# A change to a kernel

A Trainium2 kernel in raw Bass. Each change is traced through the code before it is run; then its result is given, and at the end why.

## The inputs

From the reference program:

~~~python
kernel_name = 'mk_flamingo_gated_d1_seqx_r2_ab2b24'
~~~

The reference program's inputs, by name, type and shape:

~~~text
x: float32 [4, 1024, 512]
ctx_1024: float32 [4, 1024, 512]
mask_BxS2_ik0: int32 [4, 1024]
g_xattn: float32 [1]
g_ffn: float32 [1]
L0_xattn_Wq: float32 [512, 512]
L0_xattn_bq: float32 [512]
L0_xattn_Wk: float32 [512, 512]
L0_xattn_bk: float32 [512]
L0_xattn_Wv: float32 [512, 512]
L0_xattn_bv: float32 [512]
L0_xattn_Wo: float32 [512, 512]
L0_xattn_bo: float32 [512]
L0_ffn_W1: float32 [2048, 512]
L0_ffn_b1: float32 [2048]
L0_ffn_W2: float32 [512, 2048]
L0_ffn_b2: float32 [512]
~~~

## The kernel

This version passes the check below. Parts that the changes do not touch are left out, as marked.

~~~python
from contextlib import ExitStack
import concourse.bass as bass
from concourse import mybir
F32 = mybir.dt.float32
F16 = mybir.dt.float16
BF16 = mybir.dt.bfloat16
I32 = mybir.dt.int32
ALU = mybir.AluOpType
ACT = mybir.ActivationFunctionType
AX = mybir.AxisListType
RMAX = bass.bass_isa.ReduceOp.max
P = 128
B, S, D, H, DK, F = 4, 1024, 512, 16, 32, 2048
TOK = B * S
# ... lines 15 to 17 left out
GH = P // DK
GROUPS = B * H // GH
KT = S // P
KEPT = 16
IN_SPACE, IN_RING = 3, 11
# ... lines 23 to 31 left out
def hold(eng, semaphore, value, passed):
    eng.wait_ge(semaphore, value)
    eng.sem_inc(passed, 1)
# ... lines 35 to 39 left out
def stage_project(nc, d, k):
    with ExitStack() as ctx:
        sb = lambda n, s, t: ctx.enter_context(nc.sbuf_tensor(n, s, t))
        sem = lambda n: ctx.enter_context(nc.semaphore(n))
# ... lines 44 to 68 left out
        RING = 6
        pj = [ctx.enter_context(nc.psum_tensor(f"proj{i}", [P, HALF], F32)) for i in range(RING)]
# ... lines 71 to 76 left out
        projected, evacuated = sem("projected"), sem("evacuated")
# ... lines 78 to 147 left out
        def _(pool):
            pool.sem_inc(cl_ready, 2)
            pool.sem_inc(ch_ready, 1)
# ... lines 151 to 157 left out
            for i, g in enumerate((d["g_xattn"], d["g_ffn"])):
# ... lines 159 to 169 left out
            pool.sem_inc(consts_done, 1)
# ... lines 171 to 182 left out
            pool.sem_inc(fill_done, 1)
            pool.wait_ge(rows_in, 16 * len(rows))
            pool.wait_ge(cl_ready, 3)
            def parts(b, s):
                n = 2 * b + s
                pool.wait_ge(c_loaded[s], 16 * (b + 1))
                hold(pool, projected, OUT * n + 8, pool_passed)
# ... lines 190 to 196 left out
            for g in range(GROUPS // B):
                of = d["key_rows"].rearrange("(b g) r s -> g b r s", b=B)[g]
                row = lambda i, n: key_rows[:, i].rearrange("b (o s) -> b o s", o=1).to_broadcast([B, n, S])
# ... lines 200 to 207 left out
        def _(pe):
            pe.sem_inc(projected, 2 * OUT)
            pe.sem_inc(turned, 2 * DC)
            def product(n, j, lh, ll, rh, rl):
                pe.wait_ge(evacuated, OUT * n + j + 1 + OUT - RING)
                for c in range(DC):
                    for part, (a, w) in enumerate(((lh, rh), (lh, rl), (ll, rh))):
                        last = nc.tensor.matmul(pj[j % RING][:], a(c), w(c), start=(c == 0 and part == 0),
                                                stop=(c == DC - 1 and part == 2))
                last.then_inc(projected, 1)
# ... lines 218 to 224 left out
            with pe.Fori(0, B) as b:
                for s in range(2):
                    n = 2 * b + s
                    pe.wait_ge(cl_ready, n + 3)
                    for e in range(4):
                        sl = slice(e * P, e * P + P)
                        product(n, e, lambda c: k.wh[:, 0, c, sl], lambda c: k.wl[:, 0, c, sl],
                                lambda c: ch[:, s, c], lambda c: cl[:, s, c])
                    pe.wait_ge(lo_done, 2)
                    for t in range(4):
                        sl = slice(t * P, t * P + P)
                        product(n, 4 + t, lambda c: ch[:, s, c, sl], lambda c: cl[:, s, c, sl],
# ... lines 237 to 244 left out
                    for e in range(4):
                        sl = slice(e * P, e * P + P)
                        product(n, 8 + e, lambda c: k.wh[:, 2, c, sl], lambda c: k.wl[:, 2, c, sl],
                                lambda c: xh[:, c], lambda c: xl[:, c])
        @block.scalar
        def _(act):
            act.sem_inc(evacuated, OUT)
            for s in range(2):
                act.sem_inc(stored[s], 16 * STORES)
# ... lines 254 to 261 left out
            def chunk(b, s, last, head=False):
                n = 2 * b + s
                for e in range(4):
                    if head and e == 3:
                        deviation(0)
                    act.wait_ge(projected, OUT * (n + 2) + e + 1)
                    act.wait_ge(km_ready, 4 * n + e + 1)
                    nc.scalar.activation(kf[:, e], pj[e % RING][:], ACT.Identity, scale=1 / W_UP,
                                         bias=k.bk[:, e:e + 1]).then_inc(evacuated, 1)
                def high(c):
                    act.wait_ge(turned, DC * (n + 2) + c + 1)
                    if c == 0:
                        act.wait_ge(projected, OUT * (n + 1) + OUT)
                    nc.scalar.copy(xh[:, c], tp[c % 2][:]).then_inc(xh_ready, 1)
                for t in range(4):
                    act.wait_ge(projected, OUT * (n + 2) + 5 + t)
# ... lines 278 to 281 left out
                    nc.scalar.activation(vf[:, s, t], pj[(4 + t) % RING][:], ACT.Copy, scale=1 / W_UP).then_inc(evacuated, 1)
# ... lines 283 to 299 left out
                for e in range(4):
                    act.wait_ge(projected, OUT * (n + 2) + 9 + e)
                    act.wait_ge(q_lo, 4 * n + e + 1)
                    nc.scalar.activation(qf[:, e], pj[(8 + e) % RING][:], ACT.Identity, scale=1 / W_UP,
# ... lines 304 to 319 left out
        def _(dve):
            dve.sem_inc(xn_ready, 8)
            dve.sem_inc(w_topped, 2)
            dve.sem_inc(keep_ready, 2)
            dve.sem_inc(xl_ready, DC)
            dve.sem_inc(km_ready, 4)
            dve.sem_inc(k_lo, 4)
            dve.sem_inc(rstd_ready, 1)
            dve.sem_inc(q_lo, 4)
# ... lines 329 to 415 left out
def load_stacks(sp, d, k, q, ks, t, loaded):
    part = lambda name: d[name].rearrange("t (h p) s -> t p h s", p=DK)[t]
    for i, name in enumerate(("QH", "QH", "QL")):
        sp.dma_start(q[i * DK:(i + 1) * DK], part(name)).then_inc(loaded, 16)
    for i, name in enumerate(("KH", "KL", "KH")):
        sp.dma_start(ks[i * DK:(i + 1) * DK], part(name)).then_inc(loaded, 16)
# ... lines 422 to 424 left out
def stage_attend(nc, d, k):
    with ExitStack() as ctx:
        out = OutputBuffers(nc, ctx, k)
        sb = lambda n, s, t: ctx.enter_context(nc.sbuf_tensor(n, s, t))
        sem = lambda n: ctx.enter_context(nc.semaphore(n))
        KP = KT // 2
        STEPS = 2 * KP
        SU = STEPS * GH
        MU = GH * S // P
        RING = 3
        NB = 3
# ... lines 436 to 439 left out
        v = [sb(f"v{i}", [P, KT, P], F32) for i in range(NB)]
# ... lines 441 to 443 left out
        xt = sb("max_rows", [P, S], F16)
# ... lines 445 to 451 left out
        ring = [ctx.enter_context(nc.psum_tensor(f"ring{i}", [P, 2, HALF], F32)) for i in range(RING)]
        oacc = ctx.enter_context(nc.psum_tensor("o_acc", [P, HALF], F32))
        dacc = ctx.enter_context(nc.psum_tensor("sum_acc", [P, HALF], F32))
        banks = [r[:, j] for r in ring for j in range(2)] + [oacc[:], dacc[:]]
        loaded = [sem(f"group_loaded{i}") for i in range(NB)]
        rows_landed = [sem(f"max_rows_landed{i}") for i in range(2)]
        x_loaded = [sem(f"x_ahead_loaded{i}") for i in range(2)]
        scores_done, exp_done, pair_done = sem("scores_done"), sem("exp_done"), sem("pair_summed")
        max_scored, max_done = sem("max_scored"), sem("max_done")
        e_ready, x_turned, xt_copied = sem("minus_max_ready"), sem("minus_max_turned"), sem("max_rows_copied")
        pv_done, o_summed, o_taken, sums_taken = sem("pv_done"), sem("o_summed"), sem("o_taken"), sem("sums_taken")
# ... lines 463 to 471 left out
        def units(step):
            count, out = {"S": 0, "M": 0, "V": 0}, []
            for kind in STEP:
                i = count[kind]
                count[kind] += 1
                if kind == "S":
                    out.append(("S", GH * step + i))
# ... lines 479 to 488 left out
        FULL = [u for s in range(STEPS) for u in units(s)]
        RINGED = [u for u in FULL if u[0] != "V"]
        PREPARE = [("M", i) for i in range(MU // 2)] + [("X", 0)] + [("M", i) for i in range(MU // 2, AHEAD)]
        FROM = -len(PREPARE) % RING
        assert len(RINGED) % RING == 0 and OWN <= GH * TURN_OWN and OWN + MU // 2 <= GH * TURN_NEXT
# ... lines 494 to 497 left out
        def steps(eng, body):
            for t in range(GROUPS):
                body(t, t // NB, t % NB, t == 0, t < GROUPS - 1)
        @block.sync
        def _(sp):
            def load(t, buf):
                if t >= 2:
                    sp.wait_ge(scores_done, SU * t)
                if t == 0:
                    sp.sem_inc(loaded[0], 16 * STACK_LOADS)
                else:
                    load_stacks(sp, d, k, qs[buf], ks[buf], t, loaded[buf])
                if t >= 2:
                    sp.wait_ge(pv_done, STEPS * (t - 1) + 2)
# ... lines 512 to 517 left out
            def body(t, u, buf, first, prepare):
                if t + 2 < GROUPS:
                    load(t + 2, (buf + 2) % NB)
# ... lines 521 to 523 left out
                if prepare:
                    max_rows(t + 1, (buf + 1) % NB, 0)
                else:
                    for s in range(2):
                        sp.wait_ge(o_stored[s], 32 * (GROUPS // B + 1))
# ... lines 529 to 543 left out
            store(GROUPS - 1, 1)
            out.sync(nc, sp, d, k, o_stored)
        @block.tensor
        def _(pe):
            def after(kind, i, t):
                if kind == "S":
                    pe.wait_ge(exp_done, SU * (t + 1) + i + 1)
# ... lines 551 to 558 left out
            def maximum(slot, i, buf):
                h, q = head_and_tile(i)
                for j in range(2):
                    for c in range(0, P, DK):
                        last = nc.tensor.matmul(ring[slot][c:c + DK, j], qs[buf][:, h, q * P + c:q * P + c + DK],
                                                ks[buf][:, h, j * HALF:(j + 1) * HALF], tile_position=(0, c), start=True, stop=True)
                last.then_inc(max_scored, 1)
            def turn(slot, x, t):
                pe.wait_ge(e_ready, 2 * t + x + 1)
                for j in range(4):
                    for c in range(0, P, DK):
                        last = nc.tensor.matmul(ring[slot][c:c + DK, 0, j * P:(j + 1) * P], k.extra[:, 4 * x + j, c:c + DK], k.id16[:],
                                                tile_position=(0, c), start=True, stop=True)
                last.then_inc(x_turned, 1)
            def product(s, part, t, buf):
                hf, kp = divmod(s, KP)
                if part < 2:
                    kt = 2 * kp + part
                    if part == 0:
                        pe.wait_ge(exp_done, SU * (t + 1) + GH * (s + 1))
                        if kp == 0:
                            pe.wait_ge(o_taken, 2 * t + hf)
                    for h in range(GH):
                        last = nc.tensor.matmul(oacc[h * DK:(h + 1) * DK], v[buf][:, kt, h * DK:(h + 1) * DK], prob[:, s % 2, h, part],
                                                tile_position=(0, h * DK), start=(kt == 0), stop=(kt == KT - 1))
                    if kt == KT - 1:
                        last.then_inc(o_summed, 1)
                else:
                    pe.wait_ge(pair_done, SU * t + GH * (s + 1))
                    if kp == 0:
                        pe.wait_ge(sums_taken, 2 * t + hf)
                    for h in range(GH):
                        last = nc.tensor.matmul(dacc[h * DK:(h + 1) * DK], k.ones[:], pair[:, s % 2, h],
                                                tile_position=(0, h * DK), start=(kp == 0), stop=(kp == KP - 1))
                    last.then_inc(pv_done, 1)
            def body(t, u, buf, first, prepare):
                at = 0
                seen = [(kind, i, t - 1) for kind, i in (PREPARE if first else RINGED)[-RING:]]
                for kind, i in FULL:
                    if kind == "V":
                        s, part = i
                        if s >= 0:
                            product(s, part, t, buf)
                        elif not first:
                            product(STEPS - 1, part, t - 1, (buf - 1) % NB)
                        continue
                    if kind in "MX" and not prepare:
                        continue
                    after(*seen[-RING])
                    slot = at % RING
                    seen.append((kind, i, t))
                    at += 1
                    if kind == "S":
                        s, h = divmod(i, GH)
                        hf, kp = divmod(s, KP)
                        if kp == 0 and h == 0:
                            pe.wait_ge(rows_landed[hf], 16 * GH * (t + 2))
                        for j in range(2):
                            kt = 2 * kp + j
                            for c in range(0, P, DK):
                                last = nc.tensor.matmul(ring[slot][c:c + DK, j], ks[buf][:, h, kt * P + c:kt * P + c + DK],
                                                        qs[buf][:, h, hf * HALF:(hf + 1) * HALF], tile_position=(0, c), start=True, stop=True)
                        last.then_inc(scores_done, 1)
                    elif kind == "M":
                        if i == 0:
                            pe.wait_ge(loaded[(buf + 1) % NB], 16 * LOADS * (u + 1 + (buf + 1) // NB))
                        maximum(slot, i, (buf + 1) % NB)
                    elif kind == "N":
                        maximum(slot, i, buf)
                    else:
                        turn(slot, i, t + (kind == "X"))
            pe.sem_inc(pv_done, STEPS + 2)
            pe.sem_inc(scores_done, 2 * SU)
            pe.wait_ge(k.group0_loaded, 16 * STACK_LOADS)
            for n, (kind, i) in enumerate(PREPARE):
                if n >= RING:
                    before, j = PREPARE[n - RING]
                    pe.wait_ge(max_done if before == "M" else xt_copied, j + 1)
                if kind == "M":
                    maximum((n + FROM) % RING, i, 0)
                else:
# ... lines 640 to 649 stand in the diff
                for i in range(SU):
                    s, h = divmod(i, GH)
                    pool.wait_ge(exp_done, SU * (t + 1) + i + 1)
                    nc.gpsimd.tensor_tensor(pair[:, s % 2, h], prob[:, s % 2, h, 0], prob[:, s % 2, h, 1], ALU.add).then_inc(pair_done, 1)
            out.weight_maximum(nc, pool)
            for i in range(2):
                pool.wait_ge(x_loaded[i], 16)
                add_output_bias(nc, k, i)
            steps(pool, body)
            out.gpsimd(nc, pool, k)
        @block.scalar
        def _(act):
            def copy_rows(slot, x, t):
                act.wait_ge(rows_landed[x], 16 * GH * (t + 1))
                act.wait_ge(x_turned, 2 * (t + 1) + x + 1)
                nc.scalar.copy(xt[:, x * HALF:(x + 1) * HALF], ring[slot][:, 0]).then_inc(xt_copied, 1)
            def minus_max(half, t):
                act.wait_ge(max_done, MU * t + (half + 1) * MU // 2)
                act.wait_ge(x_turned, 2 * t + half + 1)
                tiles = slice(half * KT // 2, (half + 1) * KT // 2)
                ex = k.extra[:].rearrange("p q (h r) -> p h r q", r=XR)
                nc.scalar.activation(ex[:, :, 0, tiles], mraw[:, half * MU // 2:(half + 1) * MU // 2].rearrange("p (h q) -> p h q", h=GH),
                                     ACT.Copy, scale=-1 / MAX_ROW).then_inc(e_ready, 1)
            def take_out(hf, t):
                n = 2 * t + hf
                act.wait_ge(on_ready, n + 1)
                act.wait_ge(o_summed, n + 1)
                nc.scalar.copy(osum[:], oacc[:]).then_inc(o_taken, 1)
            def high(hf, t):
                n = 2 * t + hf
                bias = k.bv[:, t:t + 1]
                act.wait_ge(on_ready, n + 2)
                act.wait_ge(o_stored[hf], 32 * (t + 1))
                nc.scalar.activation(oh[:, hf], on[:], ACT.Identity, bias=bias).then_inc(oh_ready, 1)
            def body(t, u, buf, first, prepare):
                at = 0
                for kind, i in FULL:
                    if kind == "V" or (kind in "MX" and not prepare):
                        continue
                    slot = at % RING
                    at += 1
                    if kind == "S":
                        s, h = divmod(i, GH)
                        if h == 0:
                            act.wait_ge(pv_done, STEPS * (t + 1) + s + 1)
                        if t == 2 and s < 2 and h == 1:
                            out.load_w(act, d, 0, s)
                        act.wait_ge(scores_done, SU * (t + 2) + i + 1)
                        nc.scalar.activation(prob[:, s % 2, h], ring[slot][:], ACT.Exp, scale=SM_SCALE).then_inc(exp_done, 1)
                        if (s, h) == (TURN_OWN - 1, 3):
                            minus_max(1, t)
                        if (s, h) == (TURN_NEXT - 1, 3) and prepare:
                            minus_max(0, t + 1)
                        if (s, h) == (KP, 3):
                            take_out(0, t)
                        if (s, h) == (0, 3) and not first:
                            take_out(1, t - 1)
                        if (s, h) == (KP + 3, 0):
                            high(0, t)
                        if (s, h) == (3, 0) and not first:
                            high(1, t - 1)
                    elif kind in "XY":
                        copy_rows(slot, i, t + (kind == "X"))
            act.sem_inc(exp_done, SU)
            for x in range(2):
                act.sem_inc(rows_landed[x], 16 * GH)
            for n, (kind, i) in enumerate(PREPARE):
                if kind == "X":
                    minus_max(i, 0)
                    copy_rows((n + FROM) % RING, i, 0)
            steps(act, body)
            take_out(1, GROUPS - 1)
            high(1, GROUPS - 1)
            out.scalar(nc, act, d, k)
        @block.vector
        def _(dve):
            def maximum(slot, i, t):
                half, at = divmod(i, MU // 2)
                dve.wait_ge(max_scored, MU * t + i + 1)
                if at == 0 and t > 0:
                    dve.wait_ge(e_ready, 2 * t + half - 1)
                nc.vector.tensor_reduce(mraw[:, i:i + 1], ring[slot][:], AX.XY, ALU.max).then_inc(max_done, 1)
            def sums_out(hf, t):
                n = 2 * t + hf
                dve.wait_ge(pv_done, STEPS + 2 + STEPS * t + (hf + 1) * KP)
                nc.vector.transpose(sums[:].rearrange("p b j -> p (b j)"), dacc[:]).then_inc(sums_taken, 1)
            def invert(hf, t):
                n = 2 * t + hf
                dve.wait_ge(sums_taken, n + 1)
# ... lines 739 to 744 left out
            def normalize(hf, t):
                n = 2 * t + hf
                dve.wait_ge(rec_ready, n + 1)
                dve.wait_ge(o_taken, n + 1)
                dve.wait_ge(oh_ready, n)
                nc.vector.tensor_tensor(on[:], osum[:], rec[:], ALU.mult).then_inc(on_ready, 1)
            def low(part, hf, t):
                cols = slice(part * HALF // 2, (part + 1) * HALF // 2)
# ... lines 753 to 760 left out
            def body(t, u, buf, first, prepare):
                at = 0
                if t == 2:
                    out.weight_scales(nc, dve, k)
                for s in range(STEPS):
                    m = 0
                    for kind, i in units(s):
                        if kind == "V":
                            continue
                        if kind in "MX" and not prepare:
                            m += kind == "M"
                        else:
                            slot = at % RING
                            at += 1
                            if kind == "N":
                                maximum(slot, i, t)
                            elif kind == "M":
                                maximum(slot, i, t + 1)
                            m += kind in "MN"
                        if kind in "MN" and (s % KP, m - 1) in AFTER:
                            piece = AFTER[s % KP, m - 1]
                            if s >= KP:
                                piece(0, t)
                            elif not first:
                                piece(1, t - 1)
            nc.vector.tensor_reduce(out.w_max[:], k.w_top[:], AX.X, ALU.max).then_inc(out.w_max_ready, 1)
            dve.sem_inc(out.x2_ready, 8)
            dve.sem_inc(x_turned, 2)
            dve.sem_inc(on_ready, 1)
            for hf in range(2):
                dve.sem_inc(o_stored[hf], 32)
            for n, (kind, i) in enumerate(PREPARE):
                if kind == "M":
                    maximum((n + FROM) % RING, i, 0)
            steps(dve, body)
            for piece in (sums_out, invert, spread, normalize, low_first, low_second):
                piece(1, GROUPS - 1)
            out.vector(nc, dve, k, banks)
def load_x(eng, d, k, b, s, loaded):
    eng.dma_start(k.xb[s], d["x"][b].rearrange("(h t p) e -> h p t e", h=2, p=P)[s]).then_inc(loaded, 16)
def add_output_bias(nc, k, s):
    return nc.gpsimd.tensor_tensor(k.xb[s], k.xb[s], k.bo[:].rearrange("p (o e) -> p o e", o=1).to_broadcast([P, 4, D]), ALU.add)
class OutputBuffers:
    def __init__(self, nc, ctx, k):
        sb = lambda n, s, t: ctx.enter_context(nc.sbuf_tensor(n, s, t))
        sem = lambda n: ctx.enter_context(nc.semaphore(n))
        TILES = TOK // P
        self.oh, self.ol = k.wh[:, 0:GH // 2], k.wl[:, 0:GH // 2]
        self.w = sb("ffn_w_in", [P, 2, F], F32)
        self.w_max, self.w_all, self.w_inv = sb("w_max", [P, 2], F32), sb("w_max_all", [P, 2], F32), sb("w_inverse", [P, 2], F32)
        self.stats = sb("ln2_stats", [P, 4, 6], F32)
        self.mv = sb("ln2_mean_var", [P, TILES, 2], F32)
        self.ext = sb("x2_row_extrema", [P, 2, TILES], F32)
        self.std = sb("ln2_std", [P, TILES], F32)
        self.spare = sb("table_spare", [P, 1], F32)
        self.o_in, self.x_loaded, self.w_loaded = ([sem(f"{n}{i}") for i in range(2)] for n in ("o_loaded", "x_again_loaded", "ffn_w_loaded"))
        self.xb_ready, self.projected, self.x2_ready, self.x2_topped = sem("x_bias_ready"), sem("out_projected"), sem("x2_ready"), sem("x2_topped")
        self.stats_done, self.aggr_done, self.std_ready = sem("stats2_done"), sem("aggr2_done"), sem("std2_ready")
        self.w_max_ready, self.w_all_ready, self.w_step = sem("w_max_ready"), sem("w_max_all_ready"), sem("w_scale_step")
        self.w_inv_ready, self.w_clipped, self.w_rounded, self.w_done = sem("w_inverse_ready"), sem("w_clipped"), sem("w_rounded"), sem("w_integers_ready")
        self.end_step = sem("ln2_step")
        self.sums = sb("ln2_sums", [P, TILES], F32)
        self.through = ctx.enter_context(nc.sbuf_tensor("ln2_passed_through", [P, 2, D], BF16))
        self.summed, self.mean_ready, self.squared = sem("ln2_summed"), sem("ln2_mean_ready"), sem("ln2_squared")
    def load_o(self, sp, d, b, s):
        cols = slice(s * HALF, (s + 1) * HALF)
        groups = lambda name: d[name].rearrange("(b g) p t -> b p g t", g=GH)[b]
        sp.dma_start(self.oh[:, s], groups("OH")[:, :, cols]).then_inc(self.o_in[s], 16)
        sp.dma_start(self.ol[:, s], groups("OL")[:, :, cols]).then_inc(self.o_in[s], 16)
    def load_w(self, act, d, b, s):
        w = self.w[:, s] if s == 0 else self.w[:, s].rearrange("p (c e) -> p c e", e=D)
        act.dma_start(w, ffn_piece(d, b, s)).then_inc(self.w_loaded[s], 16)
    def sync(self, nc, sp, d, k, o_stored):
        for b in range(1, B):
            for s in range(2):
                n = 2 * b + s
                sp.wait_ge(o_stored[s], 32 * (GROUPS // B * (b + 1) + 1))
                sp.wait_ge(self.projected, 4 * (n + 1))
                self.load_o(sp, d, b, s)
                sp.wait_ge(self.x2_ready, 4 * (n + 1))
                load_x(sp, d, k, b, s, self.x_loaded[s])
    def weight_maximum(self, nc, pool):
        pool.wait_ge(self.w_max_ready, 1)
        nc.gpsimd.partition_all_reduce(self.w_all[:], self.w_max[:], P, bass.bass_isa.ReduceOp.max).then_inc(self.w_all_ready, 1)
    def gpsimd(self, nc, pool, k):
        def clip_w(b, s):
            pool.wait_ge(self.w_rounded, 2 * b + s + 1)
            nc.gpsimd.tensor_scalar(self.w[:, s], self.w[:, s], MAGIC + 127.0, MAGIC - 127.0, ALU.min, ALU.max).then_inc(self.w_clipped, 1)
        def bias_x(n):
            pool.wait_ge(self.x_loaded[n % 2], 16 * (n // 2))
            add_output_bias(nc, k, n % 2).then_inc(self.xb_ready, 1)
        pool.sem_inc(self.xb_ready, 2)
        for b, chunks in enumerate(((2,), (3,), (4, 5), (6, 7))):
            for s in range(2):
# ... lines 855 to 867 stand in the diff
                    for g in range(GH):
                        a, al = self.oh[:, s, g, t * P:(t + 1) * P], self.ol[:, s, g, t * P:(t + 1) * P]
                        for part, (l, r) in enumerate(((a, k.wh), (a, k.wl), (al, k.wh))):
# ... lines 871 to 876 stand in the diff
        out = k.w_int[:].rearrange("p i (b n) -> p i b n", b=B)
        nc.scalar.activation(self.spare[:], k.eps[:], ACT.Sqrt)
        act.wait_ge(self.w_inv_ready, 1)
        for b, chunks in enumerate(((0, 1), (2, 3), (4,), (5, 6))):
            for s in range(2):
                act.wait_ge(self.w_loaded[s], 16 * (b + 1))
                nc.scalar.activation(self.w[:, s], self.w[:, s], ACT.Identity, scale=self.w_inv[:, s:s + 1], bias=k.magic[:, 0:1]).then_inc(self.w_rounded, 1)
            for s in range(2):
                act.wait_ge(self.w_clipped, 2 * b + s + 1)
                nc.scalar.activation(out[:, s, b], self.w[:, s], ACT.Identity, bias=k.minus_magic[:, 0:1]).then_inc(self.w_done, 1)
                if b + 1 < B:
                    act.wait_ge(self.w_done, 2 * b + s + 1)
                    self.load_w(act, d, b + 1, s)
            for n in chunks:
                self.first_statistics(nc, act, k, n)
        var = self.mv[:].rearrange("p (n t) m -> p n t m", t=4)
        std = self.std[:].rearrange("p (n t) -> p n t", t=4)
        def deviation(first, last):
            many = self.summed_tiles(first)
            act.wait_ge(self.squared, self.tiles_before(last))
            nc.scalar.activation(std[:, first:last, 0:many], var[:, first:last, 0:many, 1], ACT.Sqrt, scale=1.0 / D, bias=k.eps[:, 0:1]).then_inc(self.std_ready, 1)
            act.wait_ge(self.aggr_done, 4 * last - self.tiles_before(last))
            nc.scalar.activation(std[:, first:last, many:4], var[:, first:last, many:4, 1], ACT.Sqrt, bias=k.eps[:, 0:1]).then_inc(self.std_ready, 1)
        deviation(0, self.LATE)
        self.first_statistics(nc, act, k, 2 * B - 1)
        deviation(self.LATE, 2 * B)
        nc.scalar.activation(self.spare[:], k.eps[:], ACT.Gelu)
    LATE = 2 * B - 2
    def summed_tiles(self, n):
        return 3 if n >= self.LATE else 2
    def tiles_before(self, n):
        return sum(self.summed_tiles(i) for i in range(n))
    def first_statistics(self, nc, act, k, n):
        done = self.tiles_before(n)
        groups = [(0, 1), (2,)] if n >= self.LATE else [(0, 1)]
        if n == 2 * B - 1:
            groups = [(0,), (1,), (2,)]
        for tiles in groups:
            for t in tiles:
                act.wait_ge(self.x2_ready, 4 * (n + 2) + t + 1)
                act.wait_ge(self.squared, done + tiles[0])
                nc.scalar.activation(self.through[:, t % 2], k.x2[:, 4 * n + t], ACT.Copy, accum_out=self.sums[:, 4 * n + t:4 * n + t + 1]).then_inc(self.summed, 1)
            for t in tiles:
                act.wait_ge(self.summed, done + t + 1)
                nc.scalar.activation(self.mv[:, 4 * n + t, 0:1], self.sums[:, 4 * n + t:4 * n + t + 1], ACT.Copy, scale=1.0 / D).then_inc(self.mean_ready, 1)
            for t in tiles:
                act.wait_ge(self.mean_ready, done + t + 1)
                nc.scalar.activation(self.through[:, t % 2], k.x2[:, 4 * n + t], ACT.Square, scale=-1.0, bias=self.mv[:, 4 * n + t, 0:1],
                                     accum_out=self.mv[:, 4 * n + t, 1:2]).then_inc(self.squared, 1)
    def weight_scales(self, nc, dve, k):
        dve.wait_ge(self.w_all_ready, 1)
        nc.vector.tensor_scalar(k.w_scale[:], self.w_all[:], 1 / 127.0, 1e-8, ALU.mult, ALU.max).then_inc(self.w_step, 1)
        dve.wait_ge(self.w_step, 1)
        nc.vector.reciprocal(self.w_inv[:], k.w_scale[:]).then_inc(self.w_inv_ready, 1)
    def vector(self, nc, dve, k, banks):
        stats, mv, ext, std = self.stats, self.mv, self.ext, self.std
        for n in range(2 * B):
            s = n % 2
            own = self.summed_tiles(n)
            dve.wait_ge(self.xb_ready, n + 1)
            def residual(t):
                dve.wait_ge(self.projected, 4 * (n + 2) + t + 1)
                nc.vector.scalar_tensor_tensor(out=k.x2[:, 4 * n + t], in0=banks[4 * s + t], scalar=k.gate_up[:, 0:1],
                                               in1=k.xb[s][:, t], op0=ALU.mult, op1=ALU.add).then_inc(self.x2_ready, 1)
            def statistics(t):
                dve.wait_ge(self.x2_ready, 4 * (n + 2) + t + 1)
                if t == own and n > 0:
                    dve.wait_ge(self.aggr_done, 4 * n - self.tiles_before(n))
                nc.vector.bn_stats(stats[:, t], k.x2[:, 4 * n + t]).then_inc(self.stats_done, 1)
            def extrema(t, many):
                dve.wait_ge(self.x2_ready, 4 * (n + 2) + t + many)
                for m, op in enumerate((ALU.max, ALU.min)):
                    nc.vector.tensor_reduce(ext[:, m, 4 * n + t:4 * n + t + many], k.x2[:, 4 * n + t:4 * n + t + many], AX.X, op,
                                            negate=(m == 1)).then_inc(self.x2_topped, 1)
            def aggregate():
                dve.wait_ge(self.stats_done, 4 * (n + 1) - self.tiles_before(n + 1))
                for t in range(own, 4):
                    nc.vector.bn_aggr(mv[:, 4 * n + t], stats[:, t]).then_inc(self.aggr_done, 1)
            if n < 2 * B - 1:
                for t in range(4):
# ... lines 957 to 977 left out
        for m, op in enumerate((ALU.add, ALU.subtract)):
            nc.vector.tensor_tensor(k.top2[:, :, m], ext[:, m], k.shift2[:], op)
def stage_up(nc, d, k):
    with ExitStack() as ctx:
        sb = lambda n, s, t: ctx.enter_context(nc.sbuf_tensor(n, s, t))
        sem = lambda n: ctx.enter_context(nc.semaphore(n))
        TILES, TC = TOK // P, TOK // S
        PER = TILES // TC
        UNITS = TC * FC
        NG, NX, NQ = 8, 8, 2
# ... lines 988 to 990 left out
        RING = 4
        ring = [ctx.enter_context(nc.psum_tensor(f"hid{i}", [P, 2, HALF], F32)) for i in range(RING)]
# ... lines 993 to 1009 left out
        STORED = UNITS - KEPT
        RINGED = STORED + NG
        slot = lambda u: u % NG if u < RINGED else u - STORED
        gelu = lambda u: k.kept[:, slot(u)]
# ... lines 1014 to 1016 left out
        run_of = lambda u: SPLIT // 2 + u // 2 if u < SPLIT else len(HALVES) + next(r for r, (first, n) in enumerate(RUNS) if first <= u < first + n)
        turned, spread = ring[0][0:2, 0, 0:P], ring[1][:, 0, 0:2]
        @block.sync
        def _(sp):
# ... lines 1021 to 1028 left out
            for at in range(IN_SPACE):
                load_hidden(sp, d, k, at)
# ... lines 1031 to 1060 left out
        def _(dve):
# ... lines 1062 to 1072 left out
            for r, (half, first, n) in enumerate(HALVES):
                dve.wait_ge(gelu_done, done(half, first + n - 1))
                run = k.kept[:, first:first + n, 0:HALF] if half == "A" else k.kept[:, first:first + n, HALF:S]
                nc.vector.tensor_reduce(k.toph[:, r, 0:1], run, AX.XY, ALU.max)
                nc.vector.tensor_reduce(k.toph[:, r, 1:2], run, AX.XY, ALU.min, negate=True).then_inc(top_step, 1)
            for r, (first, n) in enumerate(RUNS, len(HALVES)):
                dve.wait_ge(gelu_done, done("H", first + n - 1))
                run = k.kept[:, slot(first):slot(first) + n].rearrange("p n t -> p (n t)")
# ... lines 1081 to 1083 left out
        def _(pe):
            par.across(nc, pe, k, turned, spread)
            keep_warm(nc, ring[RING - 1][:, 1], k.w_int[:, 0, 0:P], k.w_int[:, 0, 0:HALF], 9)
            for n, (kind, i) in enumerate(FLOW):
                if n >= RING:
                    before, j = FLOW[n - RING]
# ... lines 1090 to 1093 left out
                out = ring[n % RING]
                if kind == "T":
# ... lines 1096 to 1102 left out
                    if i < PER // 2:
                        keep_warm(nc, ring[RING - 1][:, 1], k.w_int[:, 0, 0:P], k.w_int[:, 0, 0:HALF], 3)
                    continue
# ... lines 1106 to 1114 left out
            pe.wait_ge(gelu_done, done("H", UNITS - RING))
            keep_warm(nc, ring[(len(FLOW) - RING) % RING][:, 0], k.w_int[:, 0, 0:P], k.w_int[:, 0, 0:HALF], 70)
        @block.scalar
        def _(act):
# ... lines 1119 to 1127 left out
            for tiles in range(4):
                scale(tiles)
            tiles = 4
            for n, (kind, i) in enumerate(FLOW):
                src = ring[n % RING]
                if kind == "T":
                    if tiles < EARLY:
                        scale(tiles)
                        tiles += 1
# ... lines 1137 to 1143 left out
                    continue
# ... lines 1145 to 1150 left out
                cols = {"A": slice(0, HALF), "B": slice(HALF, S), "H": slice(0, S)}[kind]
                nc.scalar.activation(gelu(i)[:, cols], src[:].rearrange("p j t -> p (j t)")[:, cols], ACT.Gelu,
                                     bias=k.b1[:, i % FC:i % FC + 1], scale=par.both).then_inc(gelu_done, 1)
class Params:
    def __init__(self, nc, ctx, name):
# ... lines 1156 to 1159 left out
        self.top_ready = ctx.enter_context(nc.semaphore(f"{name}_top_ready"))
        self.top_turned = ctx.enter_context(nc.semaphore(f"{name}_top_turned"))
        self.diag_ready = ctx.enter_context(nc.semaphore(f"{name}_top_diagonal_ready"))
        self.all_ready = ctx.enter_context(nc.semaphore(f"{name}_top_all_ready"))
        self.step = ctx.enter_context(nc.semaphore(f"{name}_params_step"))
# ... lines 1165 to 1198 left out
LOADED = [o for o in ORDER if o[0] < 2 * B - 2]
def kept_piece(k, n, q):
    return k.kept[:, q * HQ:(q + 1) * HQ, (n % 2) * HALF:(n % 2 + 1) * HALF]
def loaded_piece(k, at):
    slot = at % IN_RING
    return k.g_in[:, slot] if slot < IN_SPACE else kept_piece(k, *ORDER[slot - IN_SPACE])
def load_hidden(sp, d, k, at):
    n, q = LOADED[at]
    sp.dma_start(loaded_piece(k, at), d["G"][n // 2].rearrange("m p t -> p m t")[:, q * HQ:(q + 1) * HQ, (n % 2) * HALF:(n % 2 + 1) * HALF]).then_inc(k.g_loaded[at % IN_RING], 16)
def stage_down(nc, d, k):
    with ExitStack() as ctx:
        sb = lambda n, s, t: ctx.enter_context(nc.sbuf_tensor(n, s, t))
        sem = lambda n: ctx.enter_context(nc.semaphore(n))
        CH = 2 * B
        Q, NG = HQ, IN_RING
        NQ = FC // Q
        PARTS = [(0, 0, 1), (0, 1, 1), (0, 2, 2)] + [(c, q * Q, Q) for c in range(CH) for q in range(NQ) if c + q > 0]
        last_part = lambda n, q: max(i for i, (c, m, _) in enumerate(PARTS) if (CHUNKS[c], m // Q) == (n, q))
# ... lines 1217 to 1219 left out
        banks = [ctx.enter_context(nc.psum_tensor(f"down{i}", [P, D], F32)) for i in range(8)]
        turned, spread = banks[6][0:2, 0:P], banks[7][:, 0:2]
        assert KEPT == FC
        def piece(i):
            c, m, many = PARTS[i]
            n, q = CHUNKS[c], m // Q
            if (n, q) in LOADED:
                at = LOADED.index((n, q))
                return loaded_piece(k, at)[:, m - q * Q:m - q * Q + many], at
# ... lines 1229 to 1234 left out
        def _(sp):
            for at in range(IN_SPACE, len(LOADED)):
                sp.wait_ge(quantized, last_part(*(LOADED[at - NG] if at >= NG else ORDER[at - IN_SPACE])) + 1)
                load_hidden(sp, d, k, at)
# ... lines 1239 to 1244 left out
        def _(pool):
            for c, n in enumerate(CHUNKS[:-1]):
# ... lines 1247 to 1250 left out
        def _(dve):
# ... lines 1252 to 1254 left out
            def clip(i):
                src, at = piece(i)
                if at is not None:
                    dve.wait_ge(k.g_loaded[at % NG], 16 * (at // NG + 1))
# ... lines 1259 to 1263 left out
            def finish(c, t):
# ... lines 1265 to 1269 left out
                nc.vector.scalar_tensor_tensor(out=tile, in0=banks[4 * (c % 2) + t][:], scalar=gs[:, 0:1],
                                               in1=tile, op0=ALU.mult, op1=ALU.add).then_inc(y_ready, 1)
            clip(0)
            for i, (c, m, _) in enumerate(PARTS):
# ... lines 1274 to 1285 left out
        def _(act):
            for i, (c, m, many) in enumerate(PARTS):
# ... lines 1288 to 1293 left out
        def _(pe):
            par.across(nc, pe, k, turned, spread)
            keep_warm(nc, banks[5][:], k.w_int[:, 1, 0:P], k.w_int[:, 1, 0:HALF], 12)
            def product(c, m, t):
                return nc.tensor.matmul(banks[4 * (c % 2) + t][:], hq[c % 2][:, m, t * P:(t + 1) * P],
                                        k.w_int[:, 1, m * D:(m + 1) * D], start=(m == 0), stop=(m == FC - 1))
            for i, (c, first, many) in enumerate(PARTS):
# ... lines 1301 to 1303 left out
                if i < len(PARTS) - 1:
                    for m in range(first, first + many):
                        for t in range(4):
                            last = product(c, m, t)
                    if first + many == FC:
                        last.then_inc(multiplied, 1)
                else:
                    for t in range(4):
                        for m in range(first, first + many):
                            last = product(c, m, t)
                        last.then_inc(tile_multiplied, 1)
def build(nc, d):
# ... lines 1316 to 1318 left out
    with ExitStack() as ctx:
# ... lines 1320 to 1329 left out
        k.top2 = sb("xn2_extrema", [P, TOK // P, 2], F32)
        k.rstd2, k.shift2 = sb("ln2_rstd", [P, TOK // P], F32), sb("ln2_shift", [P, TOK // P], F32)
        k.x2 = sb("x2", [P, TOK // P, D], F32)
        k.w_int = sb("ffn_w_int", [P, 2, DC * F], BF16)
        with ExitStack() as attention:
# ... lines 1335 to 1338 left out
            with ExitStack() as inner:
                si = lambda n, s, t: inner.enter_context(nc.sbuf_tensor(n, s, t))
                k.bq, k.bk, k.bv = si("bq_cols", [P, DC], F32), si("bk_cols", [P, DC], F32), si("bv_cols", [P, GROUPS], F32)
# ... lines 1342 to 1346 left out
                k.q_rows = si("query_row_consts", [XR, GH, S], F16)
                k.extra = si("minus_max_cols", [P, KT, GH * XR], F16)
                k.parts_stored = [inner.enter_context(nc.semaphore(f"parts_stored{i}")) for i in range(2)]
                k.group0_loaded = inner.enter_context(nc.semaphore("group0_loaded"))
                stage_project(nc, d, k)
                stage_attend(nc, d, k)
        k.kept = sb("gelu_kept", [P, KEPT, S], F32)
# ... lines 1354 to 1359 left out
        k.g_loaded = [ctx.enter_context(nc.semaphore(f"g_loaded{i}")) for i in range(IN_RING)]
# ... lines 1361 to 1363 left out
_SCRATCH = {"QH": ((GROUPS, P, S), F16), "QL": ((GROUPS, P, S), F16), "KH": ((GROUPS, P, S), F16), "KL": ((GROUPS, P, S), F16),
            "V": ((GROUPS, P, KT, P), F32), "key_rows": ((GROUPS, XR, S), F16), "OH": ((GROUPS, P, S), F16),
            "OL": ((GROUPS, P, S), F16), "G": ((TOK // S, FC, P, S), F32)}
def kernel(**inputs):
# ... lines 1368 to 1370 left out
    a = {n: np.asarray(v) for n, v in inputs.items()}
# ... lines 1372 to 1380 left out
    for name, v in layout.items():
        arrays[f"in_{name}"] = np.ascontiguousarray(v)
        d[name] = nc.dram_tensor(f"in_{name}", v.shape, mybir.dt.from_np(v.dtype), kind="ExternalInput").ap()
    for name, (shape, dt) in _SCRATCH.items():
        d[name] = nc.dram_tensor(f"scratch_{name}", shape, dt, kind="Internal").ap()
    d["out"] = nc.dram_tensor("out", (B, S, D), F32, kind="ExternalOutput").ap()
# ... lines 1387 to 1389 left out
~~~

## The check

Each version is built for the chip and then run in the instruction-level simulator with its race detector on. The run must end, and the outputs must be finite and agree with the reference within bounds. A version can fail by a data race, a semaphore race, a deadlock, NaN or inf, wrong values, a read of memory that it has not written, or a refusal by the build. The simulator fills memory that was never written with NaN and refuses most reads of bytes that still belong to an earlier tile.

## Change 1, to the kernel above

~~~diff
--- before.py
+++ after.py
@@ -640,10 +640,16 @@
                     turn((n + FROM) % RING, i, 0)
             pe.wait_ge(loaded[0], 16 * LOADS)
             steps(pe, body)
-            for part in range(3):
+            ended = [u for u in FULL if u[0] in "SNY"]
+            left = {2 * slot + j: next((exp_done, SU * GROUPS + i + 1) for at, (kind, i) in reversed(list(enumerate(ended))) if kind == "S" and at % RING == slot)
+                    for slot in range(RING) for j in range(2)}
+            out.tensor(nc, pe, k, banks, left, range(0, 2))
+            for part in range(2):
                 product(STEPS - 1, part, GROUPS - 1, (GROUPS - 1) % NB)
-            pe.wait_ge(exp_done, SU * (GROUPS + 1))
-            out.tensor(nc, pe, k, banks, {6: (o_taken, 2 * GROUPS), 7: (sums_taken, 2 * GROUPS)})
+            out.tensor(nc, pe, k, banks, left, range(2, 4))
+            product(STEPS - 1, 2, GROUPS - 1, (GROUPS - 1) % NB)
+            left.update({6: (o_taken, 2 * GROUPS), 7: (sums_taken, 2 * GROUPS)})
+            out.tensor(nc, pe, k, banks, left, range(4, TOK // P))
         @block.gpsimd
         def _(pool):
             def body(t, u, buf, first, prepare):
@@ -855,13 +861,18 @@
                 clip_w(b, s)
             for n in chunks:
                 bias_x(n)
-    def tensor(self, nc, pe, k, banks, free):
-        pe.sem_inc(self.projected, 8)
+    def tensor(self, nc, pe, k, banks, free, tiles):
+        if tiles[0] == 0:
+            pe.sem_inc(self.projected, 8)
         for b in range(B):
             for s in range(2):
                 n = 2 * b + s
+                if not 4 * n <= tiles[-1] or 4 * n + 3 < tiles[0]:
+                    continue
                 pe.wait_ge(self.o_in[s], 32 * (b + 1))
                 for t in range(4):
+                    if 4 * n + t not in tiles:
+                        continue
                     pe.wait_ge(self.x2_ready, 4 * n + t + 1)
                     if b == 0 and 4 * s + t in free:
                         pe.wait_ge(*free[4 * s + t])
@@ -871,6 +882,8 @@
                             last = nc.tensor.matmul(banks[4 * s + t], l, r[:, 3, g], start=(g == 0 and part == 0),
                                                     stop=(g == GH - 1 and part == 2))
                     last.then_inc(self.projected, 1)
+        if tiles[-1] < TOK // P - 1:
+            return
         pe.wait_ge(self.x2_ready, 8 * B + 1)
         keep_warm(nc, banks[0], k.wh[:, 3, 0, 0:P], k.wh[:, 3, 1], 28)
     def scalar(self, nc, act, d, k):
~~~

### Trace

**1. The hunks.**
- `stage_attend`, PE tail: the three trailing `product(STEPS - 1, part, ...)` calls and `pe.wait_ge(exp_done, SU * (GROUPS + 1))` are replaced. A list `ended` and a dict `left` map banks 0 to 5 to waits on `exp_done`. The order becomes `out.tensor` for tiles 0–1, products 0 and 1 (`oacc`, bank 6), tiles 2–3, product 2 (`dacc`, bank 7), then tiles 4–31 with banks 6 and 7 added to `left`.
- `tensor` header: new parameter `tiles`; `sem_inc(self.projected, 8)` only when `tiles[0] == 0`; two `continue` filters.
- `tensor` end: early return before the `x2_ready` wait and `keep_warm`, unless the call holds the last tile.

**2. Constants.** GH = 4, GROUPS = 16, KT = 8, KP = 4, STEPS = 8, SU = 32, TOK // P = 32, RING = 3. `banks` is six ring halves, then `oacc` and `dacc`. A ring tensor `[P, 2, HALF]` spans two banks, since `banks` takes `r[:, j]` per tile of 512 columns. So slot r is banks 2r and 2r+1, matching the key `2 * slot + j`.

**3. The filters.** `not 4 * n <= tiles[-1] or 4 * n + 3 < tiles[0]` parses as (4n > last) or (4n+3 < first).
- range(0, 2): n=0 runs (0 ≤ 1), t=0,1 kept; n=1 has 4 > 1 and is skipped.
- range(2, 4): n=0 runs, t=2,3 kept; n=1 has 4 > 3.
- range(4, 32): n=0 has 3 < 4 and is skipped; n=1 to 7 run in full.

Each of the 32 tiles runs exactly once, in the old order. Only the third call has `tiles[-1]` = 31, so `keep_warm` runs once.

**4. Are the values in `left` right?** ACT does `act.sem_inc(exp_done, SU)` first, then one increment per S. After S i of group t the count is SU + SU·t + i + 1. For t = 15 that is 32·16 + i + 1, exactly `SU * GROUPS + i + 1`. The generator is consumed by `next` at once, so its `slot` is the current one.

**5. Does `ended` number the slots as PE and ACT did?** In the last group `prepare` is False. PE and ACT both skip V and `kind in "MX"`, and `at` starts at 0 in each body. The kinds left are S, N and the other turn, Y. `u[0] in "SNY"` keeps the same list in the same order, so `at % RING` agrees.

**6. Could an N or Y be a slot's last user, with `left` naming an older S?** S step KP of the second half waits on `rows_landed[1]`, which the maxima rows turned by Y feed, and the `copy_rows` for Y is on ACT's stream. ACT's `minus_max(1, t)`, placed after S `(TURN_OWN - 1, 3)`, precedes Y and follows the N units. The asserted `OWN <= GH * TURN_OWN` puts N early too. If these stand before step 4, the final 16 ringed units are all S, and the last three cover three slots with i = 29, 30, 31. The full `units` code is omitted, so this rests on the `rows_landed` dependency. Even a late Y could precede only banks whose reuse comes after the product wait, except banks 0–1; the dependency above rules it out.

An earlier N or Y read in the same slot was waited for by the later S through `after(*seen[-RING])`, so the exp count covers it.

**7. Bank conflicts for tiles 0 and 1.** They write banks 0 and 1 once slot 0's final exp is complete. ACT may still read slots 1 and 2, banks 2 to 5. The Trainium skill's PSUM page makes different banks safe for two engines at once. Bank 6 may be read by `take_out` and bank 7 by `sums_out`; neither is 0 or 1. Tiles 2 and 3 wait for slot 1's exp, and `product` part 0 has already waited `SU * 16 + 32` = 544, all exps. Tiles 4 and 5 follow the same wait. The removed wait of 544 is thereby still met before anything but tiles 0–1.

**8. Accumulation flags.** At the tail `oacc` and `dacc` have open groups (kt 0–5, kp 0–2 done) while tiles use `start=True` in banks 0–3. `first_mm` clears only the bank written, by the same page. Banks 6 and 7 keep their bits, so the last products add correctly.

**9. Can the early tiles deadlock?** Tile 0 waits on:
- `o_in[0]` ≥ 32: the else branch of the last group on SP waits `o_stored[s]` ≥ 32·5 = 160. `o_stored` begins at 32 and group 3 brings it to 160. That needs nothing from group 15. The load line itself is omitted (529 on), but the wait sits in `body`, before `store(GROUPS - 1, 1)`, the store that needs the postponed products.
- Anything SP does earlier in that body for group 14's second half relies on `product(STEPS - 1, part, t - 1, ...)`, issued within group 15's `FULL`.
- `x2_ready` ≥ 1: DVE seeds 8 before its steps.
- slot 0's exp: ACT at step 7 needs `pv_done` ≥ 8·16 + 8 = 136. Seed 10 plus 120 for groups 0–14 is 130, so six sums of group 15, steps 0–5, suffice. Only step 7's products remain after `FULL`.

No waited event needs the postponed products.

**10. Later waits.** Products 0 and 1 need exps, and `o_taken` is not waited for at kp = 3. Product 2 needs `pair_done` ≥ 512, supplied by Pool from exps alone. Then `sums_out(1, 15)` wants `pv_done` ≥ 10 + 120 + 8 = 138, and product 2 gives it. ACT's `take_out(1, 15)` needs `on_ready` ≥ 32 (seed 1 plus 31) and `o_summed` ≥ 32, both available. Tiles 6 and 7 wait for `o_taken` 32 and `sums_taken` 32 before banks 6 and 7 are overwritten. DVE runs those pieces before `out.vector`, and PE does not need a new x2 until tile 8 (`x2_ready` ≥ 9). No cycle forms.

**11. Semaphore counts.** `projected` gets its 8 once, ahead of the matmul increments. Tile 0 makes 9, as `residual(0)` expects. SP's load for n=2 waits for `projected` ≥ 12, after tile 3, so `oh[:, 0]` is not overwritten under tiles 2–3. The repeated `o_in[0]` wait in the second call precedes that load, so no second-round increment can meet it.

**12. Operands before first read.** `k.wh[:, 3]` and `k.wl[:, 3]` hold the output weights from the projection stage; the O loads touch indices 0 and 1 only. `v` for step 7 has no later writer in this stage, since `load` needs `t + 2 < GROUPS`, and no further exp or pair sum goes into `prob` or `pair`.

**13. Weighing.** The riskiest new access is tile 0 into bank 0 while ACT still works through final scores; `left[0]`, with `SU * GROUPS + i + 1`, closes it. The riskiest new wait is `o_in[0]` ahead of the last products, closed by the group-3 threshold of 160. Some uncertainty stays with the omitted `units` and SP lines. The forecast is that this version will pass.

Verdict before the run: it passes the check (chance of passing: 90 in 100).

### Result

The version passed the check. It also gave the right result on a Trainium2 chip.

## Why change 1 passed

A near version deadlocked:

~~~text
DeadlockException: Deadlock detected!
simulate(): machine quiescent with 45 timeline(s) still parked — deadlock:
  core 0 I-14098: parked on SemWait { wait: SyncWait { sync_type: semaphore, id: 182, ant_name: Some("exp_done"), wait_mode: sem_ge_imm, wait_value: Some(574), wait_reg: None }, receive_overhead_ns: 29 }
  core 0 I-15605: parked on SemWait { wait: SyncWait { sync_type: semaphore, id: 168, ant_name: Some("w_rounded"), wait_mode: sem_ge_imm, wait_value: Some(1), wait_reg: None }, receive_overhead_ns: 35 }
~~~

From that version to this one:

~~~diff
--- before.py
+++ after.py
@@ -644,5 +644,4 @@
             left = {2 * slot + j: next((exp_done, SU * GROUPS + i + 1) for at, (kind, i) in reversed(list(enumerate(ended))) if kind == "S" and at % RING == slot)
                     for slot in range(RING) for j in range(2)}
-            left = {bank: (semaphore, value + SU) for bank, (semaphore, value) in left.items()}
             out.tensor(nc, pe, k, banks, left, range(0, 2))
             for part in range(2):
~~~

Where it could most easily have broken is the wait that lets tile 0 overwrite ring slot 0 while ACT is still finishing the last group. The value must be reachable and must cover the slot's last exp.

`act.sem_inc(exp_done, SU)` seeds 32, and each exp adds 1, so after S unit i of group 15 the count is 32 + 480 + i + 1. That equals `SU * GROUPS + i + 1`: the seed is already inside it. The count ends at 544.

The near version adds SU once more through `left = {bank: (semaphore, value + SU) ...}`. Its message shows a wait for 574 = 512 + 29 + 1 + 32, above 544, so it can never be met. The parked instruction is PE's first `exp_done` wait in `out.tensor`, the one for tile 0: apart from the waits in `left`, no printed wait on `exp_done` exceeds 544. Without the extra SU the wait is 542, met by i = 29 in slot 0.

PE stuck there never issues the last products, so `o_summed` stays below 32 and `take_out(1, GROUPS - 1)` holds ACT before `out.scalar`. Pool's `clip_w` then waits for `w_rounded` 1, the second message.

At 542 nothing waited for needs the postponed products: the exps of step 7 need `pv_done` 136, that is 10 + 120 + 6. The rule is the code's own semaphore arithmetic; the message confirms the 574.

The trace in hindsight. Steps 4 and 9 decided it: the seed is counted once, giving 542 for slot 0, and no event waited for needs the products moved behind tiles 0 and 1. Step 6 rested partly on the omitted `units` lines; the near version's 574 settles that slot 0's last S is i = 29, one of the three that step named. Step 9 rested on the omitted line that loads O, step 12 on the omitted writers of `k.wh[:, 3]`; the passing run answers the doubt about a hang and about wrong weights. The chip run gave the right result as well.

To carry over. When a tail moves work ahead of the last producers and builds its own semaphore thresholds, add up seed plus every increment and check that each threshold is at most that total, covers the last reader, and depends on nothing issued behind the wait.
